# A change to a kernel

A Trainium2 kernel in raw Bass. Each change is traced through the code before it is run; then its result is given, and at the end why.

## The inputs

The reference program's inputs, by name, type and shape:

~~~text
L0_attn_a_x: float32 [4, 2048, 256]
L0_attn_a_Wq: float32 [256, 256]
L0_attn_a_bq: float32 [256]
L0_attn_a_Wk: float32 [256, 256]
L0_attn_a_bk: float32 [256]
L0_attn_a_Wv: float32 [256, 256]
L0_attn_a_bv: float32 [256]
L0_attn_a_Wo: float32 [256, 256]
L0_attn_a_bo: float32 [256]
L0_attn_b_W_KQV: float32 [768, 256]
L0_attn_b_W_O: float32 [256, 256]
L0_ffn_scores: float32 [1024, 8]
L0_ffn_expert_weights: float32 [1024, 2]
L0_ffn_expert_indices: int32 [1024, 2]
L0_ffn_w1: float32 [8, 256, 1024]
L0_ffn_w2: float32 [8, 1024, 256]
L0_ffn_bias: float32 [256]
~~~

## The kernel

This version passes the check below. Parts that the changes do not touch are left out, as marked.

~~~python
from contextlib import ExitStack
import numpy as np
import concourse.bass as bass
from concourse import mybir
F32 = mybir.dt.float32
BF16 = mybir.dt.bfloat16
I32 = mybir.dt.int32
ALU = mybir.AluOpType
ACT = mybir.ActivationFunctionType
AX_X = mybir.AxisListType.X
P = 128
B, L, D = 4, 2048, 256
H, DH = 16, 16
KD = D // P
TT = L // P
QW = 512
NQ = L // QW
E, FF, TOPK = 8, 1024, 2
FT = 1024
NFT = FT // P
NF = FF // P
ET = 2 * P
ETILES = (FT * TOPK + E * (ET - 1)) // ET
assert ETILES % 2
J = NFT * TOPK
ROUTED = 2
EPS = 1e-5
MASKED = -1e30
LOWEST = -3.0e38
SLOTS = 4
GROUP = 4
NPART = 6
Q_PARTS = (0, 0, 0, 1, 1, 2)
K_PARTS = (0, 1, 2, 0, 1, 0)
POS = 12
UNITS = sum(4 * (qt + 1) for qt in range(NQ))
BLOCKS = sum(4 * (qt + 1) for qt in range(NQ))
LOADS = 2 * NPART
CONSTS = 16 * 15
BLOCK = [(qt, kb, max(0, P * (kb - 4 * qt))) for qt in reversed(range(NQ)) for kb in range(4 * qt + 4)]
UNIT = [(qb, kc, QW if kc < qt else P * (qb - 4 * qt + 1))
        for qt in reversed(range(NQ)) for qb in range(4 * qt, 4 * qt + 4) for kc in range(qt + 1)]
HI_UNITS = sum(1 for qb, _, _ in UNIT if qb >= TT // 2)
LO, HI = -1, -2
LO_STEP, HI_STEP = 5, 32
FIRST_LO = next(n for n, x in enumerate(BLOCK) if x[0] == 1)
def stream(with_next):
    return [([n] if with_next else []) + ([LO] if n == LO_STEP else []) +
            ([HI] if with_next and n == HI_STEP else []) for n in range(BLOCKS)]
FIRST_HI = 36
FIRST_STREAM = list(range(FIRST_HI)) + [HI] + list(range(FIRST_HI, UNITS))
ITEMS = UNITS + 2
MBANKS = 3
assert ITEMS % MBANKS == 0
LAST_GROUP = {3: 3, 6: 2, 8: 1, 9: 0}
FIRST_GROUP = {0: 3, 4: 2, 7: 1, 9: 0}
GROUPS = BLOCKS // 4
ROT = 8
PV_LAG = 6
SUM_STEP, TURN_STEP = 5, 7
ACC_STEP = {19: 3, 31: 2, 39: 1}
def steps_of(h):
    return [(0, n) for n in range(ROT, BLOCKS)] + [(1, n) for n in range(ROT)]
def projections():
    seq = [("q", u) for u in range(2 * NQ)] + [("v", t) for t in range(TT // 2)]
    rest = [x for i in range(TT // 2) for x in (("v", TT // 2 + i), ("q", 2 * NQ + i))]
    done = 0
    for i, x in enumerate(rest):
        seq.append(x)
        while done < len(FIRST_STREAM) * (i + 1) // len(rest):
            seq.append(("m", done))
            done += 1
    return seq
PROJECTIONS = projections()
JOBS = [x for x in PROJECTIONS if x[0] != "m"]
def build(nc, x_in, w_a, wo_a, bqk_a, bv_a, bo_a, w_b, wo_b, tri_in, ramp_in, cos_t, sin_t, q_pos, k_pos, ones_rows,
          ident_in, mask_in, sel_in, e_w, e_idx, w1, w2, fbias, out):
    x_a = nc.dram_tensor("x_after_a", (B * L, D), F32, kind="Internal").ap()
    x_raw = nc.dram_tensor("x_before_ffn", (B * FT, D), F32, kind="Internal").ap()
    xs = nc.dram_tensor("rows_by_expert", (ETILES * ET, D), F32, kind="Internal").ap()
    ys = nc.dram_tensor("ffn_by_expert", (ETILES * ET, D), F32, kind="Internal").ap()
    with ExitStack() as ctx:
        def sb(name, shape, dt=F32):
            return ctx.enter_context(nc.sbuf_tensor(name, shape, dt))
        def sem(name):
            return ctx.enter_context(nc.semaphore(name))
        xb = sb("xb", [P, TT, D])
        xn = sb("xn", [P, TT, D])
        xT_f = sb("xT", [P, KD * L])
        parts_f = sb("parts", [P, 12 * L // 2])
        stack_f = sb("stacks", [P, 2 * SLOTS * L // 2])
        v_all = sb("v_all", [P, TT, D])
        v_head = sb("v_head", [P, 2, TT, 2 * DH])
        probs = sb("probs", [P, 8, QW])
        acc_sb = sb("acc_sb", [P, NQ, QW])
        osum = sb("osum", [P, QW])
        wqkv = sb("wqkv", [P, KD, 5 * D])
        wo = sb("wo", [P, KD, D])
        cosb = sb("cosb", [P, L])
        sinb = sb("sinb", [P, L])
        fb_bc = sb("fb_bc", [P, D])
        bqk = sb("bqk", [P, 2, KD])
        identf = sb("identf", [P, P])
        identb = sb("identb", [P, P], BF16)
# ... lines 105 to 114 left out
        rstd = sb("rstd", [P, TT])
        part_max = sb("part_max", [P, TT, NQ])
        negmax = sb("negmax", [P, TT])
        cres = sb("cres", [P, 2, TT // 2])
        cpart = sb("cpart", [P, 2, 3, TT // 2], BF16)
        crow = sb("crow", [3 * TT // 2, 2, P], BF16)
        recip = sb("recip", [P, NQ, 4])
        ewt = sb("ewt", [P, NFT, TOPK])
        eix = sb("eix", [P, NFT, TOPK], I32)
        slot_of = sb("slot_of", [P, J], I32)
        expert_of = sb("expert_of", [P, ETILES], I32)
        bv_bc, bo_bc = wqkv[:, 0, 3 * D:4 * D], wqkv[:, 0, 4 * D:5 * D]
        xT = xT_f[:, :].rearrange("p (k n) -> p k n", k=KD)
        oh = xT_f[:, :].rearrange("p (t d) -> p t d", d=D)
        parts = parts_f[:, :].bitcast(BF16).rearrange("p (a n) -> p a n", n=L)
        stacks = stack_f[:, :].bitcast(BF16).rearrange("p (a n) -> p a n", n=L)
        qf, res, rot1, rot2 = (probs[:, 2 * i:2 * i + 2, :] for i in range(4))
        tri, all_ones = probs[:, 1, 0:P], probs[:, 1, P:2 * P]
        choice = probs[:, 0, 0:J]
        onehot, before, rank = (probs[:, 2 + i, 0:E * J].rearrange("p (e j) -> p e j", e=E) for i in range(3))
        n_of, tiles_of, tiles_to, base_of = (probs[:, 5, i * E:(i + 1) * E] for i in range(4))
        slot_f, expert_f, ramp = (probs[:, 6, i * J:i * J + n] for i, n in enumerate((J, ETILES, ETILES)))
        o_t = acc_sb[:, :, 0:D]
        staged = parts_f[:, 12 * L // 2 - TT * D:].rearrange("p (t d) -> p t d", d=D)
        w1_sb = stack_f[:, 0:2 * KD * FF].rearrange("p (s k f) -> p s k f", s=2, k=KD)
        w2_sb = stack_f[:, 2 * KD * FF:].rearrange("p (s f d) -> p s f d", s=2, f=NF)
        hid = parts_f[:, 0:NF * ET].rearrange("p (f n) -> p f n", f=NF)
        xs_sb, xsT, ys_sb = (parts_f[:, NF * ET + i * 4 * D:NF * ET + (i + 1) * 4 * D]
                             .rearrange("p (s c n) -> p s c n", s=2, c=2) for i in range(3))
        picked = v_all
        def part(proj, half, i):
            return parts[:, (half * 2 + proj) * 3 + i, :]
        def q_stack(s):
            return stacks[:, 2 * s, :]
        def k_stack(s):
            return stacks[:, 2 * s + 1, :]
        ps_s = ctx.enter_context(nc.psum_tensor("ps_s", [P, 3, QW], F32))
        ps_m = ctx.enter_context(nc.psum_tensor("ps_m", [P, MBANKS, QW], F32))
        ps_acc = ctx.enter_context(nc.psum_tensor("ps_acc", [P, QW], F32))
        ps_o = ctx.enter_context(nc.psum_tensor("ps_o", [P, QW], F32))
        c_ps = [ps_m[:, i, 0:P // 2].bitcast(BF16) for i in range(MBANKS)]
        def ring(i):
            return (ps_s[:, 0, :], ps_s[:, 1, :], ps_s[:, 2, :], ps_acc[:, :])[i % 4]
        y_bank = (ps_m[:, 2, 0:D], ps_o[:, 0:D])
        def s_bank(j, n):
            return (n + j) % 3, (1, 4, 4)[n] if j == 0 and n < 3 else 3
        passed = sem("passed")
        consts_in = sem("consts_in")
        weights_in = sem("weights_in")
        xb_in = sem("xb_in")
        xn_in = sem("xn_in")
        x_stored = sem("x_stored")
        ones_in = sem("ones_in")
        q_scaled = sem("q_scaled")
        stack_in = [sem(f"stack_in{s}") for s in range(SLOTS)]
        rows_in = [[sem(f"rows_in{g}{s}") for s in range(SLOTS)] for g in range(2)]
        dve_step = sem("dve_step")
        pool_step = sem("pool_step")
        var_ready = sem("var_ready")
        sd_ready = sem("sd_ready")
        rstd_out = sem("rstd_out")
        xn_ready = sem("xn_ready")
        xn_turned = sem("xn_turned")
        xT_ready = sem("xT_ready")
        v_mm = sem("v_mm")
        v_ready = sem("v_ready")
        qk_mm = sem("qk_mm")
        rotated = sem("rotated")
        roped = sem("roped")
# ... lines 184 to 200 left out
        o_norm = sem("o_norm")
        stack_free = sem("stack_free")
        ot_mm = sem("ot_mm")
        ot_out = sem("ot_out")
# ... lines 205 to 211 left out
        table_ready = sem("table_ready")
        xs_zeroed = sem("xs_zeroed")
        xs_scattered = sem("xs_scattered")
        xs_in = [sem("xs_in0"), sem("xs_in1")]
# ... lines 216 to 226 left out
        c_row = (POS + 16 * NPART, 16 * NPART)
        assert H == TT == 4 * NQ
        def upto(per, ly, b16, n, more=0):
            return b16 * per + (per * (ly * B * H + n) + more)
        def item_count(ly, hb, h, at):
            if h is None:
                return upto(ITEMS, ly, hb, 0, at)
            return upto(ITEMS, ly, hb, h, len(FIRST_STREAM) + at)
        def turned(ly, b16, n):
            return b16 + (ly * B * TT + n)
        def item_at(more, n):
            return sum(len(x) for x in stream(more)[:n])
        def freed(ly, b16, kind, i):
            return ((res_out, rotated)[ly] if kind == "q" else v_ready,
                    b16 + (i + 1 if ly and kind == "q" else ly * B * TT + i + 1))
        block = ctx.enter_context(nc.Block())
        @block.sync
        def _(sp):
            for dst, src in ((identf[:, :], ident_in[0]), (identb[:, :], ident_in[1]), (mask[:, :], mask_in[0]), (early[:, :], mask_in[1]),
                             (sel[:, :], sel_in), (bv_bc, bv_a), (bo_bc, bo_a), (fb_bc[:, :], fbias),
                             (bqk[:, :, :], bqk_a), (tri, tri_in), (ramp, ramp_in), (cosb[:, :], cos_t), (sinb[:, :], sin_t),
                             (ewt[:, :, :], e_w.rearrange("(t p) k -> p t k", p=P)),
                             (eix[:, :, :], e_idx.rearrange("(t p) k -> p t k", p=P))):
                sp.dma_start(dst, src).then_inc(consts_in, 16)
            def weights(ly):
                w, w_o = ((w_a, wo_a), (w_b, wo_b))[ly]
                n = w.shape[1]
                sp.dma_start(wqkv[:, :, 0:n], w.rearrange("(k p) n -> p k n", p=P)).then_inc(weights_in, 16)
                sp.dma_start(wo[:, :, :], w_o.rearrange("(k p) n -> p k n", p=P)).then_inc(weights_in, 16)
                for s in range(SLOTS):
                    sp.dma_start(k_stack(s)[c_row[ly]:c_row[ly] + 3, :], ones_rows).then_inc(ones_in, 16)
            def load_stack(ly, b16, h):
                s = h % SLOTS
                half, r = h // 8, 16 * (h % 8)
                sp.wait_ge(stack_free, upto(1, ly, b16, h, 1))
                sp.sem_inc(passed, 1)
                if h % 8 == 0:
                    sp.wait_ge(qk_split, upto(1, ly, b16, 8 * half + 8))
                for stack, source, proj in ((q_stack(s), Q_PARTS, 0), (k_stack(s), K_PARTS, 1)):
                    for g, i in enumerate(source):
                        to = prod_row[ly] + 16 * g
                        sp.dma_start(stack[to:to + 16, :], part(proj, half, i)[r:r + 16, :]).then_inc(stack_in[s], 16)
                if ly == 0:
                    sp.dma_start(q_stack(s)[0:POS, :], q_pos[h]).then_inc(stack_in[s], 16)
                    sp.dma_start(k_stack(s)[0:POS, :], k_pos[h]).then_inc(stack_in[s], 16)
            def load_rows(ly, b16, h, g):
                s = h % SLOTS
                first = (TT // 2 * P, 0)[g]
                if g:
                    before = item_count(ly, b16, h, LO_STEP + 1 if h + 1 < H else 0)
                elif h == 0:
                    before = item_count(ly, b16, None, FIRST_HI)
                else:
                    before = item_count(ly, b16, h - 1, HI_STEP + 2)
                sp.wait_ge(item_used, before + 1)
                for i in range(3):
                    row = q_stack(s)[c_row[ly] + i:c_row[ly] + i + 1, first:first + TT // 2 * P]
                    sp.dma_start(row, crow[TT // 2 * i:TT // 2 * (i + 1), g, :]).then_inc(rows_in[g][s], 16)
            def rows_of(x, b, n=TT):
                return x.rearrange("(b t p) d -> p b t d", p=P, t=n)[:, bass.ds(b, 1), :, :]\
                    .rearrange("p o t d -> p (o t) d")
            sp.wait_ge(pool_step, 3)
            for i in range(2):
                rows = slice(i * (ETILES * ET // 2), (i + 1) * (ETILES * ET // 2))
                sp.dma_start(xs[rows, :].rearrange("(p t) d -> p (t d)", p=P), xT_f[:, 0:ETILES * ET // 2 // P * D])\
                    .then_inc(xs_zeroed, 16)
            def expert_weights(i, s):
                e = sp.value_load(expert_of[0:1, bass.ds(i, 1)], min_val=0, max_val=E - 1)
                sp.dma_start(w1_sb[:, s, :, :], w1[bass.ds(e, 1), :, :]
                             .rearrange("o (k p) f -> p (o k) f", p=P)).then_inc(ew_in[s], 16)
                sp.dma_start(w2_sb[:, s, :, :], w2[bass.ds(e, 1), :, :]
                             .rearrange("o (f p) d -> p (o f) d", p=P)).then_inc(ew_in[s], 16)
            def slots(x, i):
                return x.rearrange("(i c p) d -> p i c d", p=P, c=2)[:, bass.ds(i, 1), :, :]\
                    .rearrange("p o c d -> p (o c) d")
            def store_ys(ly, i, s):
                sp.wait_ge(ys_out, 2 * i + (ly * 2 * ETILES + 3))
                sp.sem_inc(passed, 1)
                sp.dma_start(slots(ys, i), ys_sb[:, s, :, :]).then_inc(ys_stored[s], 16)
            stored = 32 * B + 16
            def batch(ly, b, last):
                b16 = b * TT
                x_from = (x_in, x_a)[ly]
                for h in range(3):
                    load_stack(ly, b16, h)
                load_rows(ly, b16, 0, 0)
                load_rows(ly, b16, 0, 1)
                sp.wait_ge(x_stored, b * 32 + (ly * stored + 1))
                sp.sem_inc(passed, 1)
                sp.dma_start(xb[:, :, :], rows_of(x_from, b)).then_inc(xb_in, 16)
                sp.wait_ge(xn_turned, turned(ly, b16, TT))
                sp.sem_inc(passed, 1)
                if last:
                    sp.dma_start(xn[:, 0:NFT, :], rows_of(x_raw, ROUTED, NFT)).then_inc(xn_in, 16)
                else:
                    sp.dma_start(xn[:, :, :], rows_of(x_from, b + 1)).then_inc(xn_in, 16)
                for h in range(H):
                    if h + 3 < H:
                        load_stack(ly, b16, h + 3)
                    if h + 1 < H:
                        load_rows(ly, b16, h + 1, 0)
                        load_rows(ly, b16, h + 1, 1)
                if last:
                    sp.wait_ge(stack_free, upto(1, ly, b16, H, SLOTS))
                    sp.wait_ge(table_ready, 2)
                    expert_weights(0, 0)
                    expert_weights(1, 1)
                sp.wait_ge((x_ready, y_added)[ly], upto(1, ly, b16, TT))
                sp.sem_inc(passed, 1)
                sp.dma_start(rows_of(x_raw, b, NFT), xb[:, 0:NFT, :]).then_inc(x_stored, 16)
                sp.wait_ge(x_staged, upto(1, ly, b16, TT))
                sp.sem_inc(passed, 1)
                sp.dma_start(rows_of((x_a, out)[ly], b), staged).then_inc(x_stored, 16)
            for ly in range(2):
                weights(ly)
                if ly == 0:
                    sp.dma_start(xn[:, :, :], rows_of(x_in, 0)).then_inc(xn_in, 16)
                with sp.Fori(0, B - 1) as b:
                    batch(ly, b, False)
                batch(ly, B - 1, True)
                for s in range(2):
                    if s == 0:
                        sp.wait_ge(xs_scattered, (ly + 1) * 16 * J)
                    sp.dma_start(xs_sb[:, s, :, :], slots(xs, s)).then_inc(xs_in[s], 16)
                sp.wait_ge(x_stored, ly * stored + 32 * B + 1)
                sp.dma_start(xb[:, 0:NFT, :], rows_of(x_raw, ROUTED, NFT)).then_inc(xb_in, 16)
                if ly == 0:
                    sp.dma_start(xn[:, :, :], rows_of(x_a, 0)).then_inc(xn_in, 16)
                def next_tile(i, s):
                    sp.wait_ge(fy_mm, 2 * i + (ly * 2 * ETILES - 2))
                    sp.sem_inc(passed, 1)
                    sp.dma_start(xs_sb[:, s, :, :], slots(xs, i)).then_inc(xs_in[s], 16)
                    expert_weights(i, s)
                    store_ys(ly, i - 2, s)
                with sp.Fori(1, ETILES // 2) as ip:
                    for s in range(2):
                        next_tile(2 * ip + s, s)
                next_tile(ETILES - 1, 0)
                store_ys(ly, ETILES - 2, 1)
                store_ys(ly, ETILES - 1, 0)
                sp.wait_ge(ffn_out, (ly + 1) * NFT)
                to = (x_a, out)[ly][ROUTED * L:ROUTED * L + FT, :].rearrange("(t p) d -> p t d", p=P)
                sp.dma_start(to, xb[:, 0:NFT, :]).then_inc(x_stored, 16)
                sp.wait_ge(x_stored, (ly + 1) * stored + 1)
        @block.gpsimd
        def _(pool):
            pool.memset(v_head[:, :, :, :], 1.0).then_inc(pool_step, 1)
            pool.memset(zeros[:, :], 0.0).then_inc(pool_step, 1)
            pool.memset(xT_f[:, :], 0.0).then_inc(pool_step, 1)
            pool.wait_ge(pool_step, 3)
            steps = 3
            per_group = 3
            def copy_v_head(slot, h):
                pool.sem_inc(passed, 1)
                pool.tensor_copy(v_head[:, slot, :, 0:DH], v_all[:, :, bass.ds(DH * h, DH)])\
                    .then_inc(v_head_ready, 1)
            def split_max(ly, hb, h, g):
                cols = (slice(TT // 2, TT), slice(0, TT // 2))[g]
                pool.wait_ge(m_ready, upto(2, ly, hb, h, g + 1))
                pool.sem_inc(passed, 1)
                pool.tensor_copy(cpart[:, g, 0, :], negmax[:, cols]).then_inc(pool_step, 1)
                pool.wait_ge(pool_step, upto(2 * per_group, ly, hb, h, steps + g * per_group + 1))
                pool.tensor_tensor(cres[:, g, :], negmax[:, cols], cpart[:, g, 0, :], ALU.subtract)\
                    .then_inc(pool_step, 1)
                pool.wait_ge(pool_step, upto(2 * per_group, ly, hb, h, steps + g * per_group + 2))
                pool.sem_inc(passed, 1)
                pool.tensor_copy(cpart[:, g, 1, :], cres[:, g, :]).then_inc(pool_step, 1)
                pool.wait_ge(pool_step, upto(2 * per_group, ly, hb, h, steps + g * per_group + 3))
                pool.tensor_tensor(cpart[:, g, 2, :], cres[:, g, :], cpart[:, g, 1, :], ALU.subtract)\
                    .then_inc(c_ready, 1)
            def head(ly, hb, h, slot, col_head):
                split_max(ly, hb, h, 0)
                split_max(ly, hb, h, 1)
                copy_v_head(slot, col_head)
            def batch(ly, b, last):
                b16 = b * TT
                for u in range(4 * NQ):
                    if ly:
                        pool.wait_ge(rotated, b16 + (u + 1))
                        if u >= 2:
                            pool.wait_ge(res_out, upto(1, ly, b16, u - 1))
                        pool.tensor_tensor(qf[:, u % 2, :], rot1[:, u % 2, :], rot2[:, u % 2, :], ALU.add)\
                            .then_inc(roped, 1)
                    else:
                        half, proj, n = u // 8, u // 4 % 2, u % 4
                        p2, p3 = (part(proj, half, i)[:, n * QW:(n + 1) * QW] for i in (1, 2))
                        pool.wait_ge(part2_out, upto(1, ly, b16, u + 1))
                        pool.tensor_tensor(p3, res[:, u % 2, :], p2, ALU.subtract).then_inc(qk_split, 1)
                    if u == 13:
                        split_max(ly, b16, 0, 0)
                pool.wait_ge(v_ready, upto(1, ly, b16, TT))
                copy_v_head(0, 0)
                split_max(ly, b16, 0, 1)
                with pool.Fori(0, (H - 2) // 2) as i:
                    hb = b16 + 2 * i
                    for j in range(2):
                        head(ly, hb, j + 1, (j + 1) % 2, 2 * i + j + 1)
                head(ly, b16, H - 1, (H - 1) % 2, H - 1)
                if last:
                    pool.wait_ge(table_ready, 2)
                    pool.wait_ge(xs_zeroed, 32)
                    pool.wait_ge(xn_ready, (ly + 1) * (B + 1) * TT)
                    for j in range(J):
                        pool.indirect_dma_start(xs[:, :], bass.IndirectOffsetOnAxis(ap=slot_of[:, j:j + 1], axis=0),
                                                xn[:, j // TOPK, :], None).then_inc(xs_scattered, 16)
                for t in range(TT):
                    pool.wait_ge((x_ready, y_added)[ly], upto(1, ly, b16, t + 1))
                    pool.tensor_tensor(staged[:, t, :], xb[:, t, :], fb_bc[:, :], ALU.add).then_inc(x_staged, 1)
            for ly in range(2):
# ... lines 436 to 440 left out
                for j in range(J):
                    j = j % NFT * TOPK + j // NFT
                    pool.indirect_dma_start(picked[:, j, :], None, ys[:, :],
                                            bass.IndirectOffsetOnAxis(ap=slot_of[:, j:j + 1], axis=0))\
                        .then_inc(picked_in[j % TOPK], 16)
        @block.scalar
        def _(act):
            def turn_out(ly, b16, n):
                for t in range(n):
                    act.wait_ge(xn_turned, turned(ly, b16, t + 1))
                    act.activation(xT[:, :, t * P:(t + 1) * P],
                                   ps_m[:, t % MBANKS, 0:D].rearrange("p (k n) -> p k n", k=KD), ACT.Copy)\
                        .then_inc(xT_ready, 1)
            def std(norm):
                act.wait_ge(var_ready, norm + 1)
                act.activation(sd[:, :], vpe[:, :], ACT.Sqrt).then_inc(sd_ready, 1)
            def acc_evac(ly, hb, h, qt):
                act.wait_ge(pv_mm, upto(GROUPS, ly, hb, h, {3: 4, 2: 7, 1: 9, 0: 10}[qt]))
                if qt == NQ - 1:
                    act.wait_ge(sum_mm, upto(1, ly, hb, h, 1))
                act.activation(acc_sb[:, qt, :], ps_acc[:, :], ACT.Copy).then_inc(acc_out, 1)
            def exp_block(ly, hb, h, j, n, opening):
                qt, kb, q0 = BLOCK[n]
                act.wait_ge(s_mm, upto(BLOCKS, ly, hb, h, n + 1))
                if not opening:
                    act.wait_ge(pv_mm, upto(GROUPS, ly, hb, h, n // 4 - 1))
                act.activation(probs[:, n % 8, 0:QW - q0], ps_s[:, s_bank(j, n)[0], q0:QW], ACT.Exp)\
                    .then_inc(exp_done, 1)
            def head(ly, hb, h, j, more, after):
                for dh, n in steps_of(h):
                    if not dh or more:
                        exp_block(ly, hb, h + dh, (j + dh) % GROUP, n, False)
                    if not dh and n in ACC_STEP:
                        acc_evac(ly, hb, h, ACC_STEP[n])
                    if not more and not dh and n == 28:
                        std(after)
                    if dh and n == 3:
                        acc_evac(ly, hb, h, 0)
                    if dh and n == SUM_STEP + 1:
                        act.wait_ge(sum_mm, upto(1, ly, hb, h, 2))
                        act.activation(osum[:, :], ps_o[:, :], ACT.Copy).then_inc(sum_out, 1)
            def place(u, i):
                half, proj, n = u // 8, u // 4 % 2, u % 4
                return part(proj, half, i)[:, n * QW:(n + 1) * QW]
            def part1(ly, b16, u):
                half, proj = u // 8, u // 4 % 2
                if u == 2 * NQ:
                    act.wait_ge(x_stored, b16 * 2 + (ly * (32 * B + 16) + 1))
                if ly == 0:
                    act.wait_ge(qk_mm, upto(1, ly, b16, u + 1))
                    act.activation(place(u, 0), ring(JOBS.index(("q", u))), ACT.Identity,
                                   bias=bqk[:, proj, half:half + 1]).then_inc(part1_out, 1)
                else:
                    act.wait_ge(roped, b16 + (u + 1))
                    act.activation(place(u, 0), qf[:, u % 2, :], ACT.Copy).then_inc(part1_out, 1)
            def part2(ly, b16, u):
                act.wait_ge(res_out, upto(1, ly, b16, u + 1))
                act.activation(place(u, 1), res[:, u % 2, :], ACT.Copy).then_inc(part2_out, 1)
            act.wait_ge(consts_in, CONSTS)
            act.activation(bqk[:, 0, :], bqk[:, 0, :], ACT.Copy, scale=DH ** -0.5).then_inc(q_scaled, 1)
            for ly in range(2):
                act.wait_ge(weights_in, 32 * (ly + 1))
# ... lines 503 to 509 left out
                with act.Fori(0, B) as b:
                    b16 = b * TT
                    turn_out(ly, b16, TT)
                    for kind, i in PROJECTIONS:
                        if kind == "v" and ly:
                            act.wait_ge(v_mm, upto(1, ly, b16, i + 1))
                            act.activation(v_all[:, i, :], ring(2 * JOBS.index((kind, i)))[:, 0:D], ACT.Copy)\
                                .then_inc(v_ready, 1)
                        if kind == "q":
                            if i % (2 * NQ) >= ly:
                                part1(ly, b16, i - ly)
                            if i % (2 * NQ) >= ly + 1:
                                part2(ly, b16, i - ly - 1)
                            if i % (2 * NQ) == 2 * NQ - 1:
                                for k in range(i - ly + 1, i + 1):
                                    part2(ly, b16, k - 1)
                                    part1(ly, b16, k)
                                part2(ly, b16, i)
                    act.wait_ge(qk_split, upto(1, ly, b16, TT))
                    for n in range(ROT):
                        exp_block(ly, b16, 0, 0, n, True)
                    with act.Fori(0, H // GROUP - 1) as i:
# ... lines 532 to 544 left out
                def turn_slots(i, s):
                    act.wait_ge(xs_turned, i + (ly * ETILES + 1))
                    act.activation(xsT[:, s, :, :], ps_m[:, s, :].rearrange("p (k n) -> p k n", k=KD), ACT.Copy)\
                        .then_inc(xsT_ready, 1)
                def hidden(i, s, more):
                    for f in range(NF):
                        act.wait_ge(h_mm, i * NF + (ly * ETILES * NF + f + 1))
                        act.activation(hid[:, f, :], ring(f)[:, 0:ET], ACT.Gelu).then_inc(gelu_out, 1)
                    if more:
                        turn_slots(i + 1, 1 - s)
# ... lines 555 to 560 left out
        def _(pe):
            pe.wait_ge(consts_in, CONSTS)
            pe.wait_ge(pool_step, 2)
            pe.sem_inc(stack_free, SLOTS)
            for done in (acc_out, sum_mm, o_norm, x_stored, ys_out):
# ... lines 566 to 573 left out
            def turn_xn(ly, b16, n):
                for t in range(n):
                    pe.wait_ge(xn_ready, b16 + (ly * (B + 1) * TT + t + 1))
                    if t >= MBANKS:
                        pe.wait_ge(xT_ready, turned(ly, b16, t - MBANKS + 1))
                    for k in range(KD):
                        mm = pe.transpose(ps_m[:, t % MBANKS, k * P:(k + 1) * P], xn[:, t, k * P:(k + 1) * P],
                                          identf[:, :])
                    mm.then_inc(xn_turned, 1)
# ... lines 583 to 604 left out
            def item(ly, hb, h, at, what, slot):
# ... lines 606 to 621 left out
                pe.matmul(ps_m[:, bank, 0:w], q_stack(slot)[0:rows, qb * P:(qb + 1) * P],
                          k_stack(slot)[0:rows, kc * QW:kc * QW + w], start=True, stop=True).then_inc(item_mm, 1)
            def stack_count(ly, hb, h, slot):
                per_a, per_b = 16 * (LOADS + 2), 16 * LOADS
                per = (per_a, per_b)[ly]
                before = per_a * B * (H // SLOTS) if ly else 0
                return hb * (per // SLOTS) + (before + per // SLOTS * (h - slot) + per)
            def rows_count(ly, hb, h, slot):
                per = 16 * 3
                return hb * (per // SLOTS) + per // SLOTS * (ly * B * H + h - slot + SLOTS)
            def scores(ly, hb, h, n, slot, opening):
                qt, kb, q0 = BLOCK[n]
                rows = c_row[ly] + 3
# ... lines 635 to 647 left out
            def times_v(ly, hb, h, g, slot):
                fresh = g in FIRST_GROUP
                if fresh:
                    pe.wait_ge(acc_out, upto(NQ, ly, hb, h, NQ - FIRST_GROUP[g]))
                if g == GROUPS - 1:
                    pe.matmul(ps_acc[:, :], zeros[0:P // 2, :], q_stack(slot)[0:P // 2, 0:QW], start=True, stop=False,
                              skip_group_check=True).then_inc(stack_free, 1)
                    fresh = False
                pe.wait_ge(exp_done, upto(BLOCKS, ly, hb, h, 4 * g + 4))
# ... lines 657 to 669 left out
            def sum_up(ly, hb, h):
                pe.wait_ge(acc_out, upto(NQ, ly, hb, h, NQ + 1))
                pe.wait_ge(o_norm, upto(1, ly, hb, h, 1))
                for qt in range(NQ):
                    mm = pe.matmul(ps_o[32 * qt:32 * qt + 32, :], sel[:, :], acc_sb[:, qt, :], start=True, stop=True)
                mm.then_inc(sum_mm, 1)
            def turn_sum(ly, hb, h):
                pe.wait_ge(sum_out, upto(1, ly, hb, h, 1))
                for c in range(4):
                    mm = pe.transpose(ps_o[:, c * P:(c + 1) * P], osum[:, c * P:(c + 1) * P], identf[:, :])
                mm.then_inc(o_mm, 1)
            def one_block(ly, hb, h, n, slot, more, opening):
                scores(ly, hb, h, n, slot, opening)
                at = item_at(more, n)
                for what in stream(more)[n]:
                    item(ly, hb, h, at, what, (slot + 1) % SLOTS)
                    at += 1
                if n >= PV_LAG and (n - PV_LAG) % 4 == 0:
                    times_v(ly, hb, h, (n - PV_LAG) // 4, slot)
# ... lines 689 to 701 left out
            for ly in range(2):
                pe.wait_ge(weights_in, 32 * (ly + 1))
                pe.wait_ge(q_scaled, (2, 4)[ly])
                pe.wait_ge(ones_in, 16 * SLOTS * (ly + 1))
                with pe.Fori(0, B) as b:
                    b16 = b * TT
# ... lines 708 to 715 left out
                    pe.wait_ge(v_ready, upto(1, ly, b16, TT))
                    pe.wait_ge(*freed(ly, b16, "q", 4 * NQ - 1))
                    for n in range(ROT):
                        one_block(ly, b16, 0, n, 0, True, True)
# ... lines 720 to 744 left out
                def turn_slots(i, s):
                    pe.wait_ge(xs_in[s], (i - s) * 8 + (ly * 16 * ((ETILES + 1 - s) // 2) + 16))
                    for k in range(KD):
                        for c in range(2):
                            mm = pe.transpose(ps_m[:, s, k * ET + c * P:k * ET + (c + 1) * P],
                                              xs_sb[:, s, c, k * P:(k + 1) * P], identf[:, :])
                    mm.then_inc(xs_turned, 1)
# ... lines 752 to 778 left out
        def _(dve):
            dve.memset(part_max[:, :, :], LOWEST).then_inc(dve_step, 1)
            dve.wait_ge(consts_in, CONSTS)
            count = 1
            def done(ins):
                nonlocal count
                ins.then_inc(dve_step, 1)
                count += 1
                dve.wait_ge(dve_step, count)
# ... lines 788 to 818 left out
            done(dve.tensor_scalar(expert_f, expert_f, float(E - 1), 1.0, ALU.min, ALU.mult))
            dve.tensor_copy(expert_of[:, :], expert_f).then_inc(table_ready, 1)
            dve.wait_ge(table_ready, 2)
            setup_steps = count
            ln_steps = 6
            def norm(nth):
                def base(k):
                    return nth * ln_steps + (setup_steps + k)
                dve.wait_ge(xn_in, nth * 16 + 16)
                for t in range(TT):
                    mm = dve.bn_stats(stats[:, t, :], xn[:, t, :])
                mm.then_inc(dve_step, 1)
                dve.wait_ge(dve_step, base(1))
                dve.sem_inc(passed, 1)
                for t in range(TT):
                    mm = dve.bn_aggr(mv[:, t, :], stats[:, t, :])
                mm.then_inc(dve_step, 1)
                dve.wait_ge(dve_step, base(2))
                dve.tensor_scalar_add(vpe[:, :], mv[:, :, 1], EPS).then_inc(var_ready, 1)
                dve.wait_ge(sd_ready, nth + 1)
                dve.reciprocal(r0[:, :], sd[:, :]).then_inc(dve_step, 1)
                dve.wait_ge(dve_step, base(3))
                dve.tensor_tensor(r1[:, :], r0[:, :], r0[:, :], ALU.mult).then_inc(dve_step, 1)
                dve.wait_ge(dve_step, base(4))
                dve.tensor_tensor(r1[:, :], r1[:, :], vpe[:, :], ALU.mult).then_inc(dve_step, 1)
                dve.wait_ge(dve_step, base(5))
                dve.tensor_scalar(r1[:, :], r1[:, :], -0.5, 1.5, ALU.mult, ALU.add).then_inc(dve_step, 1)
                dve.wait_ge(dve_step, base(6))
                dve.tensor_tensor(rstd[:, :], r0[:, :], r1[:, :], ALU.mult).then_inc(rstd_out, 1)
                dve.wait_ge(rstd_out, nth + 1)
                for t in range(TT):
                    dve.tensor_scalar(xn[:, t, :], xn[:, t, :], mv[:, t, 0:1], rstd[:, t:t + 1],
                                      ALU.subtract, ALU.mult).then_inc(xn_ready, 1)
            def use_item(ly, hb, h, at, what):
                before = item_count(ly, hb, h, at)
                bank = (len(FIRST_STREAM) * (h is not None) + at) % MBANKS
                dve.wait_ge(item_mm, before + 1)
                if what in (LO, HI):
                    g = (1, 0)[what == HI]
                    dve.tensor_copy(crow[:, g, :], c_ps[bank][0:3 * TT // 2, :]).then_inc(item_used, 1)
                    return
                qb, kc, w = UNIT[what]
                if kc == qb // 4:
                    dve.sem_inc(passed, 1)
                    dve.tensor_tensor_reduce(ps_m[:, bank, 0:w], ps_m[:, bank, 0:w], mask[:, QW - w:QW], 1.0, LOWEST,
                                             ALU.add, ALU.max, part_max[:, qb, kc:kc + 1]).then_inc(item_used, 1)
                else:
                    dve.reduce_max(part_max[:, qb, kc:kc + 1], ps_m[:, bank, 0:w], AX_X).then_inc(item_used, 1)
                if what + 1 in (HI_UNITS, UNITS):
                    g = (HI_UNITS, UNITS).index(what + 1)
                    cols = (slice(TT // 2, TT), slice(0, TT // 2))[g]
                    dve.wait_ge(item_used, before + 1)
                    dve.tensor_reduce(negmax[:, cols], part_max[:, cols, :], AX_X, ALU.max, negate=True)\
                        .then_inc(m_ready, 1)
            def beside(ly, hb, h, more, n):
                at = item_at(more, n)
                for what in stream(more)[n]:
                    use_item(ly, hb, h, at, what)
                    at += 1
            def normalise(ly, hb, h, col):
                o = ps_o[:, :].rearrange("p (c q d) -> p q c d", c=4, q=NQ)
                dve.wait_ge(o_mm, upto(1, ly, hb, h, 1))
                dve.reciprocal(recip[:, :, :], o[:, :, :, DH]).then_inc(recip_out, 1)
                dve.wait_ge(recip_out, upto(1, ly, hb, h, 1))
                dve.tensor_tensor(oh[:, :, bass.ds(col, DH)].rearrange("p (q c) d -> p q c d", c=4), o[:, :, :, 0:DH],
                                  recip[:, :, :].rearrange("p q (c o) -> p q c o", o=1).broadcast_to([P, NQ, 4, DH]),
                                  ALU.mult).then_inc(o_norm, 1)
            def head(ly, hb, h, more, more2, col, nth):
                if not more:
                    for n in range(ROT, BLOCKS):
                        beside(ly, hb, h, more, n)
                    norm(nth)
                for dh, n in steps_of(h):
                    if dh and more:
                        beside(ly, hb, h + 1, more2, n)
                    if not dh and more:
                        beside(ly, hb, h, more, n)
                normalise(ly, hb, h, col)
            def rotate(b16, u):
                n = u % 4
                cols = slice(n * QW, (n + 1) * QW)
                job = JOBS.index(("q", u))
                dve.wait_ge(qk_mm, upto(1, 1, b16, u + 1))
                if u >= 2:
                    dve.wait_ge(roped, b16 + (u - 1))
                dve.tensor_tensor(rot1[:, u % 2, :], ring(2 * job), cosb[:, cols], ALU.mult)
                dve.tensor_tensor(rot2[:, u % 2, :], ring(2 * job + 1), sinb[:, cols], ALU.mult).then_inc(rotated, 1)
            def place(u, i):
                half, proj, n = u // 8, u // 4 % 2, u % 4
                return part(proj, half, i)[:, n * QW:(n + 1) * QW]
            def rest(ly, b16, u):
                half, proj = u // 8, u // 4 % 2
                dve.wait_ge(part1_out, upto(1, ly, b16, u + 1))
                if u >= 2:
                    dve.wait_ge(qk_split, upto(1, ly, b16, u - 1))
                if ly == 0:
                    dve.scalar_tensor_tensor(out=res[:, u % 2, :], in0=ring(JOBS.index(("q", u))),
                                             scalar=bqk[:, proj, half:half + 1], in1=place(u, 0),
                                             op0=ALU.add, op1=ALU.subtract).then_inc(res_out, 1)
                else:
                    dve.tensor_tensor(res[:, u % 2, :], qf[:, u % 2, :], place(u, 0), ALU.subtract)\
                        .then_inc(res_out, 1)
            def part3(b16, u):
                dve.wait_ge(part2_out, upto(1, 1, b16, u + 1))
                dve.tensor_tensor(place(u, 2), res[:, u % 2, :], place(u, 1), ALU.subtract).then_inc(qk_split, 1)
            norm(0)
            for ly in range(2):
                with dve.Fori(0, B) as b:
                    b16 = b * TT
                    for kind, i in PROJECTIONS:
                        if kind == "m":
                            use_item(ly, b16, None, i, FIRST_STREAM[i])
                        elif kind == "v" and ly == 0:
                            dve.wait_ge(v_mm, upto(1, ly, b16, i + 1))
                            dve.tensor_tensor(v_all[:, i, :], ring(JOBS.index((kind, i)))[:, 0:D], bv_bc, ALU.add)\
                                .then_inc(v_ready, 1)
                        elif kind == "q" and ly == 0:
                            rest(ly, b16, i)
                        elif kind == "q":
                            rotate(b16, i)
                            if i % 8 >= 1:
                                rest(ly, b16, i - 1)
                            if i % 8 >= 2:
                                part3(b16, i - 2)
                            if i % 8 == 7:
                                part3(b16, i - 1)
                                rest(ly, b16, i)
                                part3(b16, i)
                    for n in range(ROT):
                        beside(ly, b16, 0, True, n)
                    with dve.Fori(0, H // GROUP - 1) as i:
# ... lines 950 to 969 left out
                def ys_tile(i, s):
                    for c in range(2):
                        dve.wait_ge(fy_mm, 2 * i + (ly * 2 * ETILES + c + 1))
                        if c == 0:
                            dve.wait_ge(ys_stored[s], (i - s) * 8 + (ly * 16 * ((ETILES + 1 - s) // 2) + 16))
                        dve.tensor_copy(ys_sb[:, s, c, :], y_bank[c]).then_inc(ys_out, 1)
# ... lines 976 to 986 left out
def kernel(**inputs):
# ... lines 988 to 998 left out
    bqk = np.stack([g["L0_attn_a_bq"].reshape(KD, P).T, g["L0_attn_a_bk"].reshape(KD, P).T], axis=1)
# ... lines 1000 to 1003 left out
    cos_t = np.cos(freqs).astype(np.float32)[:, feat // 2].T
    sin_t = (np.sin(freqs).astype(np.float32)[:, feat // 2] * np.where(feat % 2, 1, -1)).T.astype(np.float32)
    slopes = np.power(np.float32(2.0), (np.float32(-8.0) * np.arange(1, H + 1, dtype=np.float32) / np.float32(H)))
    slopes = slopes.astype(np.float32)
    cut, rest = [], slopes.copy()
# ... lines 1009 to 1011 left out
        rest = (rest - cut[-1]).astype(np.float32)
# ... lines 1013 to 1026 left out
    for q in range(4):
        for d in range(DH + 1):
            sel[2 * DH * q + d, d] = 1.0
    def rows(v):
        return np.ascontiguousarray(np.broadcast_to(v[None, :], (P, D)))
    arrays = {
# ... lines 1033 to 1043 left out
    for name, a in arrays.items():
        a = np.ascontiguousarray(a)
        maps[name + "_dram"] = a
        aps[name] = nc.dram_tensor(name + "_dram", a.shape, mybir.dt.from_np(a.dtype), kind="ExternalInput").ap()
    aps["ident_in"] = (aps.pop("ident_f"), aps.pop("ident_b"))
    aps["mask_in"] = (aps.pop("late_keys"), aps.pop("early_queries"))
    aps["out"] = nc.dram_tensor("out_dram", (B * L, D), F32, kind="ExternalOutput").ap()
# ... lines 1051 to 1054 left out
~~~

## The check

Each version is built for the chip and then run in the instruction-level simulator with its race detector on. The run must end, and the outputs must be finite and agree with the reference within bounds. A version can fail by a data race, a semaphore race, a deadlock, NaN or inf, wrong values, a read of memory that it has not written, or a refusal by the build. The simulator fills memory that was never written with NaN and refuses most reads of bytes that still belong to an earlier tile. The race detector takes semaphore waits and drains, with what follows from them, as order. Queue order serves between TensorE's matmuls and transposes, except in the row-tile case below; on another engine it does not order a compute instruction's write after an earlier compute instruction's read, whatever the distance. It also counts as data races, when nothing orders them, two engines on one PSUM bank and 32-partition quadrant, reads included; two matmuls from different row tiles of one tiling mode into one bank and quadrant; and two Pool instructions in which different Q7 cores both read or both write the same 16 partitions, the cores being counted from each operand's start partition. A wait on an engine's compute instruction covers its earlier compute instructions. Most reads of SBUF or PSUM bytes last written under another tensor's name are refused, padding included.

## Change 1, to the kernel above

~~~diff
--- before.py
+++ after.py
@@ -36,7 +36,7 @@
 UNITS = sum(4 * (qt + 1) for qt in range(NQ))
 BLOCKS = sum(4 * (qt + 1) for qt in range(NQ))
 LOADS = 2 * NPART
-CONSTS = 16 * 15
+CONSTS = 16 * 13
 BLOCK = [(qt, kb, max(0, P * (kb - 4 * qt))) for qt in reversed(range(NQ)) for kb in range(4 * qt + 4)]
 UNIT = [(qb, kc, QW if kc < qt else P * (qb - 4 * qt + 1))
         for qt in reversed(range(NQ)) for qb in range(4 * qt, 4 * qt + 4) for kc in range(qt + 1)]
@@ -55,15 +55,17 @@
 LAST_GROUP = {3: 3, 6: 2, 8: 1, 9: 0}
 FIRST_GROUP = {0: 3, 4: 2, 7: 1, 9: 0}
 GROUPS = BLOCKS // 4
-ROT = 8
+ROT = 9
 PV_LAG = 6
-SUM_STEP, TURN_STEP = 5, 7
+SUM_STEP, TURN_STEP = 6, 8
 ACC_STEP = {19: 3, 31: 2, 39: 1}
 def steps_of(h):
     return [(0, n) for n in range(ROT, BLOCKS)] + [(1, n) for n in range(ROT)]
 def projections():
-    seq = [("q", u) for u in range(2 * NQ)] + [("v", t) for t in range(TT // 2)]
-    rest = [x for i in range(TT // 2) for x in (("v", TT // 2 + i), ("q", 2 * NQ + i))]
+    early_v = 10
+    seq = [("q", u) for u in range(2 * NQ)] + [("v", t) for t in range(early_v)] + [("q", 2 * NQ)]
+    rest = [("q", 2 * NQ + 1 + i // 2) if i % 2 else ("v", early_v + i // 2) for i in range(2 * (TT - early_v))]
+    rest.append(("q", 4 * NQ - 1))
     done = 0
     for i, x in enumerate(rest):
         seq.append(x)
@@ -165,6 +167,7 @@
         xn_in = sem("xn_in")
         x_stored = sem("x_stored")
         ones_in = sem("ones_in")
+        rope_in = sem("rope_in")
         q_scaled = sem("q_scaled")
         stack_in = [sem(f"stack_in{s}") for s in range(SLOTS)]
         rows_in = [[sem(f"rows_in{g}{s}") for s in range(SLOTS)] for g in range(2)]
@@ -244,17 +247,20 @@
         def _(sp):
             for dst, src in ((identf[:, :], ident_in[0]), (identb[:, :], ident_in[1]), (mask[:, :], mask_in[0]), (early[:, :], mask_in[1]),
                              (sel[:, :], sel_in), (bv_bc, bv_a), (bo_bc, bo_a), (fb_bc[:, :], fbias),
-                             (bqk[:, :, :], bqk_a), (tri, tri_in), (ramp, ramp_in), (cosb[:, :], cos_t), (sinb[:, :], sin_t),
+                             (bqk[:, :, :], bqk_a), (tri, tri_in), (ramp, ramp_in),
                              (ewt[:, :, :], e_w.rearrange("(t p) k -> p t k", p=P)),
                              (eix[:, :, :], e_idx.rearrange("(t p) k -> p t k", p=P))):
                 sp.dma_start(dst, src).then_inc(consts_in, 16)
+            sp.dma_start(xn[:, :, :], x_in.rearrange("(b t p) d -> p b t d", p=P, t=TT)[:, 0, :, :]).then_inc(xn_in, 16)
             def weights(ly):
                 w, w_o = ((w_a, wo_a), (w_b, wo_b))[ly]
                 n = w.shape[1]
                 sp.dma_start(wqkv[:, :, 0:n], w.rearrange("(k p) n -> p k n", p=P)).then_inc(weights_in, 16)
                 sp.dma_start(wo[:, :, :], w_o.rearrange("(k p) n -> p k n", p=P)).then_inc(weights_in, 16)
+            def ones_rows_of_k(ly):
                 for s in range(SLOTS):
                     sp.dma_start(k_stack(s)[c_row[ly]:c_row[ly] + 3, :], ones_rows).then_inc(ones_in, 16)
+            weights(0)
             def load_stack(ly, b16, h):
                 s = h % SLOTS
                 half, r = h // 8, 16 * (h % 8)
@@ -288,13 +294,17 @@
             sp.wait_ge(pool_step, 3)
             for i in range(2):
                 rows = slice(i * (ETILES * ET // 2), (i + 1) * (ETILES * ET // 2))
-                sp.dma_start(xs[rows, :].rearrange("(p t) d -> p (t d)", p=P), xT_f[:, 0:ETILES * ET // 2 // P * D])\
+                sp.dma_start(xs[rows, :].rearrange("(p t) d -> p t d", p=P), v_all[:, 0:ETILES * ET // 2 // P, :])\
                     .then_inc(xs_zeroed, 16)
-            def expert_weights(i, s):
-                e = sp.value_load(expert_of[0:1, bass.ds(i, 1)], min_val=0, max_val=E - 1)
-                sp.dma_start(w1_sb[:, s, :, :], w1[bass.ds(e, 1), :, :]
+            for dst, src in ((cosb[:, :], cos_t), (sinb[:, :], sin_t)):
+                sp.dma_start(dst, src).then_inc(rope_in, 16)
+            def expert(i):
+                return sp.value_load(expert_of[0:1, bass.ds(i, 1)], min_val=0, max_val=E - 1)
+            def expert_w1(i, s):
+                sp.dma_start(w1_sb[:, s, :, :], w1[bass.ds(expert(i), 1), :, :]
                              .rearrange("o (k p) f -> p (o k) f", p=P)).then_inc(ew_in[s], 16)
-                sp.dma_start(w2_sb[:, s, :, :], w2[bass.ds(e, 1), :, :]
+            def expert_w2(i, s):
+                sp.dma_start(w2_sb[:, s, :, :], w2[bass.ds(expert(i), 1), :, :]
                              .rearrange("o (f p) d -> p (o f) d", p=P)).then_inc(ew_in[s], 16)
             def slots(x, i):
                 return x.rearrange("(i c p) d -> p i c d", p=P, c=2)[:, bass.ds(i, 1), :, :]\
@@ -327,10 +337,10 @@
                         load_rows(ly, b16, h + 1, 0)
                         load_rows(ly, b16, h + 1, 1)
                 if last:
-                    sp.wait_ge(stack_free, upto(1, ly, b16, H, SLOTS))
                     sp.wait_ge(table_ready, 2)
-                    expert_weights(0, 0)
-                    expert_weights(1, 1)
+                    for k in range(SLOTS):
+                        sp.wait_ge(stack_free, upto(1, ly, b16, H - SLOTS + k + 1, SLOTS))
+                        (expert_w1, expert_w2)[k // 2](k % 2, k % 2)
                 sp.wait_ge((x_ready, y_added)[ly], upto(1, ly, b16, TT))
                 sp.sem_inc(passed, 1)
                 sp.dma_start(rows_of(x_raw, b, NFT), xb[:, 0:NFT, :]).then_inc(x_stored, 16)
@@ -338,9 +348,7 @@
                 sp.sem_inc(passed, 1)
                 sp.dma_start(rows_of((x_a, out)[ly], b), staged).then_inc(x_stored, 16)
             for ly in range(2):
-                weights(ly)
-                if ly == 0:
-                    sp.dma_start(xn[:, :, :], rows_of(x_in, 0)).then_inc(xn_in, 16)
+                ones_rows_of_k(ly)
                 with sp.Fori(0, B - 1) as b:
                     batch(ly, b, False)
                 batch(ly, B - 1, True)
@@ -352,11 +360,13 @@
                 sp.dma_start(xb[:, 0:NFT, :], rows_of(x_raw, ROUTED, NFT)).then_inc(xb_in, 16)
                 if ly == 0:
                     sp.dma_start(xn[:, :, :], rows_of(x_a, 0)).then_inc(xn_in, 16)
+                    weights(1)
                 def next_tile(i, s):
                     sp.wait_ge(fy_mm, 2 * i + (ly * 2 * ETILES - 2))
                     sp.sem_inc(passed, 1)
                     sp.dma_start(xs_sb[:, s, :, :], slots(xs, i)).then_inc(xs_in[s], 16)
-                    expert_weights(i, s)
+                    expert_w1(i, s)
+                    expert_w2(i, s)
                     store_ys(ly, i - 2, s)
                 with sp.Fori(1, ETILES // 2) as ip:
                     for s in range(2):
@@ -367,12 +377,12 @@
                 sp.wait_ge(ffn_out, (ly + 1) * NFT)
                 to = (x_a, out)[ly][ROUTED * L:ROUTED * L + FT, :].rearrange("(t p) d -> p t d", p=P)
                 sp.dma_start(to, xb[:, 0:NFT, :]).then_inc(x_stored, 16)
-                sp.wait_ge(x_stored, (ly + 1) * stored + 1)
+            sp.wait_ge(x_stored, 2 * stored + 1)
         @block.gpsimd
         def _(pool):
             pool.memset(v_head[:, :, :, :], 1.0).then_inc(pool_step, 1)
             pool.memset(zeros[:, :], 0.0).then_inc(pool_step, 1)
-            pool.memset(xT_f[:, :], 0.0).then_inc(pool_step, 1)
+            pool.memset(v_all[:, :, :], 0.0).then_inc(pool_step, 1)
             pool.wait_ge(pool_step, 3)
             steps = 3
             per_group = 3
@@ -462,7 +472,7 @@
             def exp_block(ly, hb, h, j, n, opening):
                 qt, kb, q0 = BLOCK[n]
                 act.wait_ge(s_mm, upto(BLOCKS, ly, hb, h, n + 1))
-                if not opening:
+                if not opening or n >= 8:
                     act.wait_ge(pv_mm, upto(GROUPS, ly, hb, h, n // 4 - 1))
                 act.activation(probs[:, n % 8, 0:QW - q0], ps_s[:, s_bank(j, n)[0], q0:QW], ACT.Exp)\
                     .then_inc(exp_done, 1)
@@ -923,12 +933,16 @@
                 dve.tensor_tensor(place(u, 2), res[:, u % 2, :], place(u, 1), ALU.subtract).then_inc(qk_split, 1)
             norm(0)
             for ly in range(2):
+                if ly:
+                    dve.wait_ge(rope_in, 32)
                 with dve.Fori(0, B) as b:
                     b16 = b * TT
                     for kind, i in PROJECTIONS:
                         if kind == "m":
                             use_item(ly, b16, None, i, FIRST_STREAM[i])
                         elif kind == "v" and ly == 0:
+                            if i == 0:
+                                dve.wait_ge(xs_zeroed, 32)
                             dve.wait_ge(v_mm, upto(1, ly, b16, i + 1))
                             dve.tensor_tensor(v_all[:, i, :], ring(JOBS.index((kind, i)))[:, 0:D], bv_bc, ALU.add)\
                                 .then_inc(v_ready, 1)
~~~

### Trace

1. Hunks in order.
 - CONSTS 240→208.
 - ROT 8→9, SUM_STEP 6, TURN_STEP 8; `projections` reordered with `early_v = 10`.
 - New semaphore `rope_in`; cosb/sinb loads move onto it.
 - First xn load and `weights(0)` move earlier; `ones_rows_of_k` is split off.
 - The xs zero source changes from xT_f to v_all.
 - `expert_weights` splits into `expert_w1`/`expert_w2`; four staged stack_free waits in `last`.
 - `weights(1)` goes into layer 0's tail; the per-layer x_stored wait becomes one final wait.
 - Pool's third memset targets v_all.
 - `exp_block` waits for n >= 8 even when opening; DVE gains waits on rope_in and xs_zeroed.

2. CONSTS. Remaining loads: two identities, mask, early, sel, bv, bo, fb, bqk, tri, ramp, ewt, eix. That is 13, so 208 is the full count. `rope_in` gets 2*16 = 32, and DVE waits 32 before layer 1's loop. `rotate` is the only printed reader of cosb and sinb. Closed.

3. Does ROT = 9 let exp overwrite a live probs slot? Opening block 8 writes slot 0, last filled by block 0. The added wait is pv_mm at `n // 4 - 1` = 1, so group 0 is complete. PE runs that group at n = 6, since (6-6)%4 = 0, waiting for only four exps. Thus the wait is met before block 8's scores matter. For head h+1, block 0 waits at -1, meaning nine groups of head h, and group 8 is what held slots 0..3. Block 9 waits for group 0, whose slots 0..3 include slot 1. The slots are safe. How `scores` treats `opening` at n = 8 is partly left out.

4. Sum and turn. ACT copies osum at dh n = 7, PE sums at 6 and turns at 8, all below ROT. ACT needs sum_mm after exp 7; PE issues the sum at step 6. `turn_sum` waits sum_out, and DVE's `normalise` follows item 8 and waits o_mm. `sum_up` waits o_norm for the prior head, so ps_o is never shared. LO_STEP 5 stays in the rotated part and HI_STEP 32 in the main part, and item indices are unchanged. `head` on PE is left out.

5. PROJECTIONS. seq: q0..q7, v0..v9, q8; rest: v10, q9, v11, q10 ... v15, q14, q15, 13 entries. That gives 16 v and 16 q. Items issued after entry i: 41*(i+1)//13 = 3, 6, 9, 12, 15, 18, 22, 25, 28, 31, 34, 37, 41. All 41 are placed.

6. Does HI (position 36) deadlock? It follows q14 (entry 11). It needs c_ready, which Pool gives after u = 13.
 - Layer 0: Pool needs part2(13), which ACT issues at q14 after part1(14), needing only q14's matmul, ahead of HI on PE. DVE's res(13) came at entry 9. HI's m_ready needs unit 27, used at entry 8.
 - Layer 1: Pool u = 13 needs rotated 14 (q13, entry 9) and res_out 12 (rest(11) at q12).
 
 Neither needs q15, so no cycle. The first items, after v10, need qk_split 8, which comes from q0..q7 alone.

7. Ring banks: `JOBS.index` gives each reader its bank; the last job is still q15, and PE waits `freed(..., "q", 4 * NQ - 1)` and v_ready 16 before opening. `project` is left out, but `freed` takes any job kind and index.

8. Zero source. ETILES = 4088//256 = 15, and 15*256/2/128 = 15 tiles of v_all's 16; shapes are [128,15,256] both ways. Pool's memset increments pool_step to 3, SP waits for 3, and DVE waits xs_zeroed 32 before v tile 0. Is xT now read unwritten? `turn_out` writes 16 tiles × 128 columns × KD, all 4096 columns, before projection. Closed.

9. Expert weights over the stacks. stack_f is 8192 fp32 columns; slot s covers 2048s to 2048(s+1). w1_sb[0], w1_sb[1], w2_sb[0], w2_sb[1] are each 2048 columns, hence slots 0..3. k = 0 waits heads 0..12 freed (H-4+1 = 13, plus 4), head 12 being slot 0; k = 3 waits for all 16. stack_free rides on PE's zero matmul after the head's last scores, and that matmul itself reads the slot. The Trainium skill's TensorE page says matmuls complete in program order, so earlier readers are covered. `value_load` now runs twice per tile, each time after table_ready.

10. `weights(1)` early. It overwrites wqkv, including bv_bc and bo_bc, and wo. SP has passed x_ready 16 for the last layer-0 batch, x_staged, and the x_stored wait; the projections and output products precede x_ready. Printed FFN lines use hid, xsT and ys_sb, not wqkv. `expert_tile` is left out.

11. What did the old place of `weights(1)` also guard? It came after SP's ffn_out wait, so PE's weights_in 64 implied that DVE was done with picked = v_all, which ACT overwrites in layer 1. Is that order lost? `pe.wait_ge(ones_in, 16 * SLOTS * (ly + 1))` needs 128, and `ones_rows_of_k(1)` is still issued after `sp.wait_ge(ffn_out, (ly + 1) * NFT)`. ACT's v copy waits v_mm, issued after that. The same wait orders the ones rows after the FFN's reads of stack_f. The order survives.

12. The removed x_stored wait. Layer 1's first xb load waits `b * 32 + (ly * stored + 1)`, at b = 0 the entire layer-0 sum, FFN store included. xn's x_a batch 0 load came after the 32*B + 1 wait; routed rows are read by later xn loads, behind the xb wait. ACT at u = 8 waits the same total. No store is issued between, so no partial count can satisfy it.

13. Weighing. The riskiest new access is ACT's layer-1 write of v_all after weights moved forward; the ones_in 128 wait behind ffn_out closes it. Next is slot 0 at opening block 8, closed by the pv_mm wait. Residual doubt sits in left-out PE lines that use ROT, and in the extra register loads. The forecast is a pass.

Verdict before the run: it passes the check (chance of passing: 85 in 100).

### Result

The version passed the check.

## Why change 1 passed

A near version failed with a data race:

~~~text
RaceCondition: Single-core race (core 0)
WRITE(xT) without proper synchronization with prior op READ(xT) that updates xs_zeroed to 32, but this WRITE only waited on xs_zeroed >= 0. The prior op is SDMA packets on HWDGE queue of SP (qSPDynamicHW) engines 0,1,2,3,4,5,6,7,8,9,10,11,12,13,14,15 (#19 on engine 0).
Prior Instruction I-72 :  SP DMACopy out=[dt.float32@rows_by_expert_set+491520:[[3840, 128], [1, 3840]]] in=[dt.float32@xT_set:[[4096, 128], [1, 3840]]] queue=qSPDynamicHW mode=Copy oob_is_err=True cce_op=AluOpType.bypass single_packet=False ant_dge_precooked=True  update:S[xs_zeroed]+=16
[cut]
~~~

From that version to this one:

~~~diff
--- before.py
+++ after.py
@@ -262,6 +262,4 @@
                     sp.dma_start(k_stack(s)[c_row[ly]:c_row[ly] + 3, :], ones_rows).then_inc(ones_in, 16)
             weights(0)
-            for dst, src in ((cosb[:, :], cos_t), (sinb[:, :], sin_t)):
-                sp.dma_start(dst, src).then_inc(rope_in, 16)
             def load_stack(ly, b16, h):
                 s = h % SLOTS
@@ -297,6 +295,8 @@
             for i in range(2):
                 rows = slice(i * (ETILES * ET // 2), (i + 1) * (ETILES * ET // 2))
-                sp.dma_start(xs[rows, :].rearrange("(p t) d -> p (t d)", p=P), xT_f[:, 0:ETILES * ET // 2 // P * D])\
+                sp.dma_start(xs[rows, :].rearrange("(p t) d -> p t d", p=P), v_all[:, 0:ETILES * ET // 2 // P, :])\
                     .then_inc(xs_zeroed, 16)
+            for dst, src in ((cosb[:, :], cos_t), (sinb[:, :], sin_t)):
+                sp.dma_start(dst, src).then_inc(rope_in, 16)
             def expert(i):
                 return sp.value_load(expert_of[0:1, bass.ds(i, 1)], min_val=0, max_val=E - 1)
@@ -383,5 +383,5 @@
             pool.memset(v_head[:, :, :, :], 1.0).then_inc(pool_step, 1)
             pool.memset(zeros[:, :], 0.0).then_inc(pool_step, 1)
-            pool.memset(xT_f[:, :], 0.0).then_inc(pool_step, 1)
+            pool.memset(v_all[:, :, :], 0.0).then_inc(pool_step, 1)
             pool.wait_ge(pool_step, 3)
             steps = 3
@@ -942,4 +942,6 @@
                             use_item(ly, b16, None, i, FIRST_STREAM[i])
                         elif kind == "v" and ly == 0:
+                            if i == 0:
+                                dve.wait_ge(xs_zeroed, 32)
                             dve.wait_ge(v_mm, upto(1, ly, b16, i + 1))
                             dve.tensor_tensor(v_all[:, i, :], ring(JOBS.index((kind, i)))[:, 0:D], bv_bc, ALU.add)\
~~~

The easiest break was the buffer that feeds the zeroing of `xs`. The change issues the first `xn` load and `weights(0)` ahead of the two zero DMAs, so `norm(0)` and the transposes can run while those DMAs still read their source.

In the near version the source was `xT_f`. The message reports `WRITE(xT)` against the DMA's `READ(xT)`, with "only waited on xs_zeroed >= 0". The writer is likely ACT's `turn_out`.

In the starting kernel the likely protection was that the `xn` load came behind the zero DMAs on the same SP rings, and `norm` waits for `xn_in`. The ones rows still come behind them, but three partitions allow at most three engines, so their count says nothing of the others.

Here the source and Pool's memset are `v_all`, whose first layer-0 write after the memset is DVE's. `dve.wait_ge(xs_zeroed, 32)` stands before tile 0, and 2*16 = 32 is full completion of both DMAs. The deciding rule, that an engine may overwrite a buffer only after its DMA reader's full count, unless it has waited for a later load on all the same rings (as in the starting kernel), comes from the message and the Trainium skill's DMA page on completion semaphores.

On a chip. No chip run of this version is shown, and a pass in the simulator leaves that open.

The trace in hindsight. The forecast was right. Step 8 decided it: it quotes the wait for `xs_zeroed` at 32 before v tile 0 and the memset's `pool_step` order. It does not say why `xT_f` had become unsafe, and step 13 ranks another `v_all` write as riskiest.

The counts 13 loads, 41 items, 28 high units, 15 tiles and 2048 columns per slot all recount.

Steps 3, 4, 7, 9, 10 and 11 lean partly on left-out lines (`scores`, `head`, `project`, `times_v`, `expert_tile`). The pass settles their doubts for the checker: ROT at 9, the early `weights(1)` and the dropped `x_stored` wait.

To carry over. When loads are moved ahead of a DMA that reads a scratch buffer, check that the buffer's next writer waits for that DMA's full semaphore count, since queue position may have been the only order.
